# A change to a kernel

A Trainium2 kernel in raw Bass. Each change is traced through the code before it is run; then its result is given, and at the end why.

## The inputs

The reference program's inputs, by name, type and shape:

~~~text
x: float32 [8, 1024, 128]
adj: float32 [8, 1024, 1024]
L0_gnn_W1: float32 [5, 128, 256]
L0_gnn_b1: float32 [5, 256]
L0_gnn_W2: float32 [5, 256, 128]
L0_gnn_b2: float32 [5, 128]
L0_gnn_fusion_w: float32 [5]
L1_gnn_epsilon: float32 []
L1_gnn_W1: float32 [128, 512]
L1_gnn_b1: float32 [512]
L1_gnn_rms_weight: float32 [512]
L1_gnn_W2: float32 [512, 128]
L1_gnn_b2: float32 [128]
L2_gnn_gamma: float32 [128]
L2_gnn_beta: float32 [128]
L2_gnn_W_self: float32 [128, 128]
L2_gnn_W_neigh: float32 [128, 128]
L3_gnn_W: float32 [128, 128]
L3_gnn_b: float32 [128]
~~~

## The kernel

This version passes the check below. Parts that the changes do not touch are left out, as marked.

~~~python
from contextlib import ExitStack
import numpy as np
import concourse.bass as bass
from concourse import mybir
B, N, D, HID = 8, 1024, 128, 512
P = 128
NB = N // P
HB = NB // 2
HALF = N // 2
KH = HID // P
G0, T0, S0 = 5, 2, 32
# ... lines 12 to 18 stand in the diff
F32R = mybir.dt.float32r
ALU = mybir.AluOpType
ACT = mybir.ActivationFunctionType
AX = mybir.AxisListType
def cnt(graph, per_graph, c):
    return graph * per_graph + c
def need(eng, sem, value):
    if isinstance(value, int) and value <= 0:
        return
    eng.wait_ge(sem, value)
def build(nc, t_in, out):
    x_d, adjT_d = t_in["x"], t_in["adjT"]
    x0_d = nc.dram_tensor("x_layer0", (T0, P, D), F32).ap()
    with ExitStack() as ctx:
        def sb(name, shape, dt=F32, where=ctx):
            return where.enter_context(nc.sbuf_tensor(name, shape, dt))
        def sem(name):
            return ctx.enter_context(nc.semaphore(name))
# ... lines 37 to 39 left out
        acc3 = [bank("acc3_0"), bank("acc3_1")]
        hid = [bank("hid_0"), bank("hid_1")]
        turn = bank("turn")
        mlp = bank("mlp")
# ... lines 44 to 47 left out
        v1H, v1L = sb("v1H", [P, N], F32R), sb("v1L", [P, N], F32R)
        v2H, v2L = sb("v2H", [P, N], F32R), sb("v2L", [P, N], F32R)
        v3H, v3L = sb("v3H", [P, N], F32R), sb("v3L", [P, N], F32R)
        colT = sb("colT", [P, N])
# ... lines 52 to 60 stand in the diff
        wsum = sb("wsum", [P, D])
        w3 = sb("w3", [P, D])
        ident = sb("ident", [P, P])
        epsH, epsL = sb("epsH", [P, P], F32R), sb("epsL", [P, P], F32R)
        wrms = sb("wrms", [P, HID])
        b2bc, gam, bet, b3bc = sb("b2bc", [P, D]), sb("gam", [P, D]), sb("bet", [P, D]), sb("b3bc", [P, D])
        b1R = sb("b1R", [2, HID], F32R)
        onesR = sb("onesR", [2, P], F32R)
        ones = sb("ones", [P, 1])
# ... lines 70 to 81 stand in the diff
        deg = sb("deg", [P, 16])
        dnz = sb("dnz", [P, 16])
# ... lines 84 to 87 left out
        sc_p = sb("sc_p", [P, 16])
        def sb0(name, shape, dt=F32):
            return sb(name, shape, dt, early)
        with ExitStack() as early:
            xr = sb0("xr", [P, T0, D])
# ... lines 93 to 127 left out
        s0_pe, x0_stored = sem("layer0_pe"), sem("x0_stored")
        c1_mm, g2_mm, out_mm = sem("c1_mm"), sem("g2_mm"), sem("out_mm")
        c1_scaled, c1_relu, g2_copied = sem("c1_scaled"), sem("c1_relu"), sem("g2_copied")
        out_scaled, out_weighted, x0_added = sem("out_scaled"), sem("out_weighted"), sem("x0_added")
        raw_in = [sem(f"raw_in_{s}") for s in range(RS)]
        xm_in, x0_in = sem("x_in"), sem("x_layer0_in")
        hi_ready, lo_ready = sem("hi_ready"), sem("lo_ready")
# ... lines 135 to 142 stand in the diff
        vL = {k: sem(f"v{k}_lo") for k in (1, 2, 3)}
        xb2 = sem("x_plus_b2")
        a1_mm, a2_mm = sem("a1_mm"), sem("a2_mm")
        a3_tile = sem("a3_tile")
        agg_copied, nb_copied, o_copied = sem("agg_copied"), sem("nb_copied"), sem("o_copied")
        agg_copied2, nb_copied2, o_copied2 = sem("agg_copied2"), sem("nb_copied2"), sem("o_copied2")
        w1_mm, turn_mm, w2_mm = sem("w1_mm"), sem("turn_mm"), sem("w2_mm")
        squared, msq, rms, weighted = sem("squared"), sem("mean_square"), sem("rms"), sem("weighted")
        silu_done, sT_copied, x1_done = sem("silu_done"), sem("sT_copied"), sem("x1_done")
        xn_steps, v2_scaled = sem("xn_steps"), sem("v2_scaled")
        xnT_mm, xnT_copied, p1_mm, p1_copied, p2_mm = (sem(s) for s in ("xnT_mm", "xnT_copied", "p1_mm", "p1_copied", "p2_mm"))
        z_done, xz_done, sp_steps, x2_done = sem("z_done"), sem("x_relu_z"), sem("softplus_steps"), sem("x2_done")
        hT_mm, hT_copied, t3_mm, v3_steps = sem("hT_mm"), sem("hT_copied"), sem("t3_mm"), sem("v3_steps")
        oT_mm, o_scaled, x3_done = sem("oT_mm"), sem("o_scaled"), sem("x3_done")
        stored = [sem("stored_0"), sem("stored_1")]
        def xcols(graph, k0, k):
            return X[:, bass.ds((graph % XS) * N + k0 * D, k * D)]
        def tile_cols(graph, j, c0, c):
            return bass.ds(((graph + 1) % 2) * (NB * N) + j * N + c0, c)
        def blk(ap, k):
            return ap[:, k * D:(k + 1) * D]
        def by_block(ap):
            return ap.rearrange("p (k d) -> p k d", d=D)
# ... lines 166 to 169 left out
        def _(sp):
            def load(c):
                for g in range(2):
                    need(sp, stored[g], cnt(c - XS, 16, 16) if not isinstance(c, int) or c >= XS else 0)
# ... lines 174 to 179 stand in the diff
                    sp.wait_ge(x0_in, cnt(c - 1, 16, 16))
                    load_x(c)
# ... lines 182 to 186 left out
            def load_x0(c):
                sp.wait_ge(xm_in, cnt(c, 16, 16))
                sp.dma_start(xcols(c, 0, 1)[0:N0, :],
                             x0_d.rearrange("t (b n) d -> (t b) n d", n=S0)[bass.ds(c, 1), 0:N0, :]
                             .rearrange("a n d -> (a n) d")).then_inc(x0_in, 16)
# ... lines 192 to 200 stand in the diff
            def store(p):
                for g in range(2):
                    sp.wait_ge(x3_done, cnt(p, 2, g + 1))
                    sp.dma_start(out[bass.ds(p, 1), g * HALF:(g + 1) * HALF, :].rearrange("a (k p) d -> p (a k) d", p=P),
                                 by_block(xcols(p, g * HB, HB))).then_inc(stored[g], 16)
# ... lines 206 to 217 left out
        def _(pe):
# ... lines 219 to 265 left out
            def a_tile(graph, acc, which, H, L, j, last_stop):
                if j % HB == 0:
                    pe.wait_ge(vH[which], cnt(graph, 2, j // HB + 1))
                    pe.wait_ge(vL[which], cnt(graph, 2, j // HB + 1))
                for g in range(2):
                    last = split_mm(acc[g][:, :], blk(H, j), blk(L, j), adjH[:, tile_cols(graph, j, g * HALF, HALF)],
                                    adjL[:, tile_cols(graph, j, g * HALF, HALF)], j == 0, last_stop and j == NB - 1)
                    if last_stop and j == NB - 1 and which == 2:
                        last.then_inc(a2_mm, 1)
                return last
            def phase_p(b, p):
# ... lines 277 to 296 left out
                if b is not None:
                    for g in range(2):
                        for k in range(HB):
                            n = g * HB + k
                            last = split_mm(blk(acc12[g], k), blk(v1H, n), blk(v1L, n), epsH[:, :], epsL[:, :],
# ... lines 302 to 308 stand in the diff
                        if s >= 2:
                            pe.wait_ge(weighted, cnt(b, NB, s - 1))
                            pe.wait_ge(squared, cnt(b, NB, s - 1))
                        elif p is not None:
# ... lines 313 to 339 stand in the diff
                        elif p is not None:
                            pe.wait_ge(p1_copied, cnt(p, 2, 2))
# ... lines 342 to 349 stand in the diff
                    if b is not None:
                        pe.wait_ge(deg_steps, cnt(b, 4, 1))
                    else:
                        pe.wait_ge(o_scaled, cnt(p - 1, 2, 2))
                else:
                    pe.wait_ge(hT_copied, cnt(p, 2, g))
                for k in range(HB):
                    last = nc.tensor.transpose(blk(acc3[0], k), blk(t[g], k), ident[:, :])
                last.then_inc(hT_mm, 1)
            def layer3_transform(p, g):
                pe.wait_ge(hT_copied, cnt(p, 2, g + 1))
                if g == 1:
                    pe.wait_ge(v3_steps, cnt(p, 4, 1))
                for k in range(HB):
                    last = mm(blk(acc3[1], k), blk(fT, k), w3[:, :], start=True, stop=True)
                last.then_inc(t3_mm, 1)
            def xn_turn(b, g):
                pe.wait_ge(xn_steps, cnt(b, 4, 2 * g + 2))
                pe.wait_ge(weighted, cnt(b, NB, NB - 1 + g))
                pe.wait_ge(squared, cnt(b, NB, NB - 1 + g))
                for k in range(HB):
                    last = nc.tensor.transpose(blk(hid[g], k), blk(xn, k), ident[:, :])
                last.then_inc(xnT_mm, 1)
            def xn_self(b, g):
                pe.wait_ge(xnT_copied, cnt(b, 2, g + 1))
                if g == 0:
                    pe.wait_ge(sT_copied, cnt(b, NB, NB))
                else:
                    pe.wait_ge(x1_done, cnt(b, NB, NB))
                for k in range(HB):
# ... lines 380 to 400 stand in the diff
            phase_r(0, None)
            with pe.Fori(1, B) as i:
                phase_p(i, i - 1)
# ... lines 404 to 409 left out
        def _(act):
# ... lines 411 to 431 left out
            def split_hi(c, j):
                act.wait_ge(raw_in[j % RS], cnt(c, 16 * (NB // RS), 16 * (j // RS + 1)))
                if not isinstance(c, int) or c >= 2:
                    act.wait_ge(a3_tile, cnt(c - 2, NB, j + 1))
                if j == 0 and (not isinstance(c, int) or c >= 1):
                    act.wait_ge(deg_steps, cnt(c - 1, 4, 3))
                a(adjH[:, tile_cols(c, j, 0, N)], raw[:, j % RS, :], ACT.Copy,
                  accum_out=deg[:, NB + j:NB + j + 1]).then_inc(hi_ready, 1)
            def layer0():
# ... lines 441 to 445 left out
                for tt in range(T0):
                    a(gt1[:, tt, 0:HALF], acc3[tt][:, :], ACT.Copy)
                    a(gt1[:, tt, HALF:], hid[tt][:, 0:P], ACT.Copy).then_inc(s0_act, 1)
                for q in range(T0 * G0):
                    act.wait_ge(c1_scaled, q + 1)
                    a(h10[:, q % 2, :], h10[:, q % 2, :], ACT.Relu).then_inc(c1_relu, 1)
                    act.wait_ge(g2_mm, q + 1)
                    need(act, out_mm, q - 1)
                    a(gt2[:, q % 2, :], turn[:, 0:E0], ACT.Copy).then_inc(g2_copied, 1)
# ... lines 455 to 465 stand in the diff
                        act.wait_ge(p1_mm, cnt(p, 2, g + 1))
                        a(z[g][:, :], p1_bank[g][:, :], ACT.Copy).then_inc(p1_copied, 1)
                    for g in range(2):
                        act.wait_ge(xz_done, cnt(p, 2, g + 1))
                        a(z[g][:, :], z[g][:, :], ACT.Abs).then_inc(sp_steps, 1)
                    for g in range(2):
                        act.wait_ge(sp_steps, cnt(p, 6, 1 + g))
                        a(z[g][:, :], z[g][:, :], ACT.Exp, scale=-1.0).then_inc(sp_steps, 1)
                    for g in range(2):
                        act.wait_ge(sp_steps, cnt(p, 6, 3 + g))
                        a(z[g][:, :], z[g][:, :], ACT.Ln, bias=1.0).then_inc(sp_steps, 1)
                    relu("ln3", p, 0)
                if b is not None:
                    act.wait_ge(a1_mm, cnt(b, 2, 1))
                    if p is not None:
                        act.wait_ge(p2_mm, cnt(p, 2, 2))
                    a(colT[:, 0:HALF], acc12[0][:, :], ACT.Copy).then_inc(agg_copied, 1)
# ... lines 483 to 492 stand in the diff
                            act.wait_ge(msq, cnt(b, NB, s - 1))
                        if not isinstance(b, int) or b or s:
# ... lines 495 to 521 stand in the diff
                    act.wait_ge(t3_mm, cnt(p, 2, 1))
                else:
# ... lines 524 to 555 stand in the diff
                    a(colT[:, 0:HALF], acc12[0][:, :], ACT.Copy).then_inc(nb_copied, 1)
            layer0()
            for g in range(2):
                relu("ln1", 0, g)
                v_hi(1, v1H, 0, g, relu_done["ln1"], cnt(0, 2, g + 1))
# ... lines 561 to 574 left out
        def _(dve):
# ... lines 576 to 646 left out
            def weights():
# ... lines 648 to 654 left out
                v.tensor_tensor(b1lo[:, :], b1r2[:, :], b1hi[:, :].bitcast(F32), ALU.subtract).then_inc(const_ready, 1)
                dve.wait_ge(const_ready, 3)
                v.tensor_tensor(epsL[:, :], epsI[:, :], epsH[:, :].bitcast(F32), ALU.subtract)
                v.tensor_scalar(b1lo[:, :], b1lo[:, :], ident[0:2, 1:2], None, ALU.mult).then_inc(const_ready, 1)
                dve.wait_ge(const_ready, 4)
                v.scalar_tensor_tensor(b1R[:, :], b1hi[:, :].bitcast(F32), ident[0:2, 0:1], b1lo[:, :],
# ... lines 661 to 692 stand in the diff
                return lambda k: blk(t[g], k)
            def degrees(b, p):
                if p is not None:
                    v.tensor_copy(sc_p[:, :], sc_b[:, :])
                dve.wait_ge(rs_mm, cnt(b, 1, 1))
                v.tensor_copy(deg[:, 0:NB], acc3[0][:, 0:NB]).then_inc(deg_steps, 1)
# ... lines 699 to 702 left out
                v.tensor_scalar(dnz[:, NB:], deg[:, NB:], 0.0, -1.0, ALU.not_equal, ALU.mult).then_inc(deg_steps, 1)
                dve.wait_ge(deg_steps, cnt(b, 4, 2))
                v.tensor_tensor(dsafe[:, :], deg[:, :], dz[:, :], ALU.add).then_inc(deg_steps, 1)
# ... lines 706 to 712 stand in the diff
                    v.tensor_copy(sc_p[:, :], sc_b[:, :]).then_inc(sc_p_last, 1)
                    dve.wait_ge(sc_p_last, 1)
                if p is not None:
                    if b is not None:
                        dve.wait_ge(deg_steps, cnt(b, 4, 2))
                    for g in range(2):
                        dve.wait_ge(p1_copied, cnt(p, 2, g + 1))
                        dve.wait_ge(p2_mm, cnt(p, 2, g + 1))
                        for k in range(HB):
                            n = g * HB + k
                            last = v.scalar_tensor_tensor(blk(z[g], k), blk(hid[g], k), sc_p[:, NB + n:NB + n + 1],
                                                          blk(z[g], k), ALU.mult, ALU.add)
                        last.then_inc(z_done, 1)
                        dve.wait_ge(z_done, cnt(p, 2, g + 1))
                        v.scalar_tensor_tensor(xcols(p, g * HB, HB), z[g][:, :], 0.0, xcols(p, g * HB, HB),
# ... lines 728 to 756 stand in the diff
                        dve.wait_ge(v3_steps, cnt(p, 4, 2 * g + 1))
                        for k in range(HB):
# ... lines 759 to 861 stand in the diff
        def _(pool):
            gp = nc.gpsimd
            def pw(dst, src, n):
                return gp.tensor_tensor(dst, src, power[:, 0:n], ALU.pow)
            def add_rows(c, j):
                pool.wait_ge(raw_in[j % RS], cnt(c, 16 * (NB // RS), 16 * (j // RS + 1)))
                n = 2 * (NB - 1)
                for h in range(2):
                    cols = slice(h * HALF, (h + 1) * HALF)
                    if j == 1:
                        if h == 0:
                            pool.wait_ge(raw_in[0], cnt(c, 16 * (NB // RS), 16))
                            if not isinstance(c, int) or c >= 1:
                                pool.wait_ge(rs_mm, cnt(c - 1, 1, 1))
                        first = raw[:, 0, cols]
# ... lines 877 to 906 stand in the diff
                        e = s % 2
# ... lines 908 to 934 stand in the diff
            pool.wait_ge(const_ready, 1)
            pool.wait_ge(s0_dve, 6)
            pw(rs0[:, :], ve0[:, :], T0).then_inc(s0_pool, 1)
            pool.wait_ge(s0_dve, 7)
# ... lines 939 to 960 stand in the diff
    def laid(a):
# ... lines 962 to 964 left out
    graph = np.arange(P) // S0
    member = np.stack([np.isin(node, g) for g in GROUPS], 1)
    mask = member[:, None, :] & member[None, :, :] & (graph[:, None] == graph[None, :])[:, :, None]
    arrays = {
# ... lines 969 to 978 left out
        "w2": np.asarray(inputs["L1_gnn_W2"]).reshape(KH, P, D).transpose(1, 0, 2).reshape(P, KH * D),
        "w3T": np.asarray(inputs["L3_gnn_W"]).T,
        "L1_gnn_epsilon": np.asarray(inputs["L1_gnn_epsilon"]).reshape(1),
    }
# ... lines 983 to 989 stand in the diff
    build(nc, t_in, out)
    return run(nc, [arrays], core_ids=[0]).results[0]["out"]
~~~

## The check

Each version is built for the chip and then run in the instruction-level simulator with its race detector on. The run must end, and the outputs must be finite and agree with the reference within bounds. A version can fail by a data race, a semaphore race, a deadlock, NaN or inf, wrong values, a read of memory that it has not written, or a refusal by the build. The simulator fills memory that was never written with NaN and refuses most reads of bytes that still belong to an earlier tile.

## Change 1, to the kernel above

~~~diff
--- before.py
+++ after.py
@@ -12,7 +12,7 @@
 E0 = 256
 N0 = 25
 XS = 3
-RS = 2
+RS = 4
 GROUPS = [list(range(25)), [0, 1, 2, 3, 4, 5, 6, 7, 8], [0, 9, 10, 11, 12, 13, 14], [6, 7, 8, 12, 13, 14],
           [3, 4, 5, 9, 10, 11]]
 F32 = mybir.dt.float32
@@ -52,9 +52,10 @@
         xn = sb("xn", [P, HALF])
         fT = sb("fT", [P, HALF])
         t = [sb("t_0", [P, HALF]), sb("t_1", [P, HALF])]
-        u = sb("u", [P, HALF])
+        t1 = [sb("t1_0", [P, HALF]), sb("t1_1", [P, HALF])]
+        u = [sb("u_0", [P, HALF]), sb("u_1", [P, HALF])]
         sT = sb("sT", [P, HALF])
-        z = [sT, u]
+        z = u
         w1 = sb("w1", [P, HID])
         w2 = sb("w2", [P, HID])
         wneigh = sb("wneigh", [P, D])
@@ -70,12 +71,14 @@
         eps = sb("eps", [P, 1])
         power = sb("power", [P, 16])
         stat6 = sb("stat6", [P, HB, 6])
-        mv = [sb("mv_0", [P, HB, 2]), sb("mv_1", [P, HB, 2])]
-        veps = [sb("veps_0", [P, HB]), sb("veps_1", [P, HB])]
-        rstd = [sb("rstd_0", [P, HB]), sb("rstd_1", [P, HB])]
+        ln = ["ln1", "ln2a", "ln2b", "ln3"]
+        def small(name, *shape):
+            return {k: [sb(f"{name}_{k}_{g}", [P, *shape]) for g in range(2)] for k in ln}
+        mv, negmean, veps = small("mv", HB, 2), small("negmean", HB), small("veps", HB)
+        rstd, shift = small("rstd", HB), small("shift", HB)
+        tick = sb("tick", [P, 2])
         junk = sb("junk", [P, HID], mybir.dt.bfloat16)
         ss = sb("ss", [P, 2])
-        tick = sb("tick", [P, 2])
         rms_eps = sb("rms_eps", [P, 1])
         sse = sb("sse", [P, 2])
         rrms = sb("rrms", [P, 2])
@@ -135,8 +138,9 @@
         summed = sem("summed")
         sc_p_last = sem("sc_p_last")
         rs_mm, deg_steps, deg_pow = sem("rs_mm"), sem("deg_steps"), sem("deg_pow")
-        ln = ["ln1", "ln2a", "ln2b", "ln3"]
         ln_steps = {k: sem(k + "_steps") for k in ln}
+        pow_done = {k: sem(k + "_pow") for k in ln}
+        xn_normed = sem("xn_normed")
         ln_rstd = {k: sem(k + "_rstd") for k in ln}
         relu_done = {k: sem(k + "_relu") for k in ("ln1", "ln2a", "ln3")}
         vH = {k: sem(f"v{k}_hi") for k in (1, 2, 3)}
@@ -174,6 +178,8 @@
                 if isinstance(c, int) and c == 0:
                     load_x(c)
                     load_tiles(c)
+                    sp.wait_ge(x0_added, T0 * G0)
+                    sp.dma_start(x0_d.rearrange("t p d -> p t d"), xr[:]).then_inc(x0_stored, 16)
                     sp.wait_ge(x0_stored, 16)
                     load_x0(c)
                 else:
@@ -192,9 +198,10 @@
             def load_tiles(c):
                 for j in range(NB):
                     if j >= RS:
-                        sp.wait_ge(summed, cnt(c, 2 * (NB - 1), 2 * max(j - RS, 1)))
-                    else:
-                        need(sp, summed, cnt(c, 2 * (NB - 1), 2 * (j - RS + 1)) if not isinstance(c, int) or c else 0)
+                        sp.wait_ge(lo_ready, cnt(c, NB, (j - RS) // 2 * 2 + 2))
+                    elif j == 0 and (not isinstance(c, int) or c):
+                        sp.wait_ge(lo_ready, cnt(c - 1, NB, NB))
+                        sp.wait_ge(rs_mm, cnt(c - 1, 1, 1))
                     sp.dma_start(raw[:, j % RS, :],
                                  adjT_d[bass.ds(c, 1), j * P:(j + 1) * P, :].rearrange("a p n -> p (a n)")
                                  ).then_inc(raw_in[j % RS], 16)
@@ -302,7 +309,7 @@
                                             False, k == HB - 1)
                         last.then_inc(a1_mm, 1)
             def phase_q(b, p):
-                for s in range(NB + HB - 1):
+                for s in range(NB + 3):
                     if b is not None and s < NB:
                         if s % HB == 0:
                             pe.wait_ge(agg_copied if s == 0 else agg_copied2, cnt(b, 1, 1))
@@ -313,27 +320,22 @@
                             pe.wait_ge(z_done, cnt(p, 2, s + 1))
                         mm(hid[s % 2][:, :], blk(colT, s), w1[:, :], start=True, stop=False)
                         mm(hid[s % 2][:, :], onesR[:, :], b1R[:, :], start=False, stop=True).then_inc(w1_mm, 1)
-                    if p is not None and s < 2:
-                        layer3_turn(b, p, s)
-                    if p is not None and 1 <= s < 3:
-                        layer3_transform(p, s - 1)
-                    if p is not None and s >= HB - 1:
-                        j = s - (HB - 1)
-                        if j == 0:
-                            pe.wait_ge(v3_steps, cnt(p, 4, 4))
-                        a_tile(p, acc3, 3, v3H, v3L, j, True).then_inc(a3_tile, 1)
-                    if b is not None and 1 <= s <= NB:
-                        k = s - 1
+                    if p is not None and s in (1, 3):
+                        layer3_turn(b, p, s // 2)
+                    if p is not None and s in (2, 4):
+                        layer3_transform(p, s // 2 - 1)
+                    if b is not None and 2 <= s <= NB + 1:
+                        k = s - 2
                         pe.wait_ge(silu_done, cnt(b, NB, k + 1))
                         if k >= 1:
                             pe.wait_ge(sT_copied, cnt(b, NB, k))
                         elif p is not None:
                             pe.wait_ge(p1_copied, cnt(p, 2, 1))
                         for h in range(KH):
-                            last = nc.tensor.transpose(blk(turn, h), blk(u, h), ident[:, :])
+                            last = nc.tensor.transpose(blk(turn, h), blk(u[k % 2], h), ident[:, :])
                         last.then_inc(turn_mm, 1)
-                    if b is not None and 2 <= s <= NB + 1:
-                        k = s - 2
+                    if b is not None and s >= 3:
+                        k = s - 3
                         pe.wait_ge(sT_copied, cnt(b, NB, k + 1))
                         if k >= 1:
                             pe.wait_ge(x1_done, cnt(b, NB, k))
@@ -342,8 +344,6 @@
                         for h in range(KH):
                             last = mm(mlp[:, 0:D], blk(sT, h), blk(w2, h), start=(h == 0), stop=(h == KH - 1))
                         last.then_inc(w2_mm, 1)
-                    if b is not None and s == NB + 2:
-                        xn_turn(b, 0)
             def layer3_turn(b, p, g):
                 pe.wait_ge(relu_done["ln3"], cnt(p, 2, g + 1))
                 if g == 0:
@@ -380,21 +380,27 @@
                     last = mm(blk(p1_bank[g], k), blk(fT, k), wsum[:, :], start=True, stop=True)
                 last.then_inc(p1_mm, 1)
             def phase_r(b, p):
-                if b is not None:
-                    xn_self(b, 0)
+                if p is not None:
+                    pe.wait_ge(v3_steps, cnt(p, 4, 4))
+                    for j in range(NB):
+                        a_tile(p, acc3, 3, v3H, v3L, j, True).then_inc(a3_tile, 1)
+                if b is not None:
+                    xn_turn(b, 0)
                 for j in range(NB):
                     if b is not None:
                         a_tile(b, acc12, 2, v2H, v2L, j, True)
+                        if j == 0:
+                            xn_self(b, 0)
                     if p is not None and j == 1:
                         for g in range(2):
                             pe.wait_ge(o_copied if g == 0 else o_copied2, cnt(p, 1, 1))
                             for k in range(HB):
                                 last = nc.tensor.transpose(blk(acc3[g], k), blk(colT, g * HB + k), ident[:, :])
                             last.then_inc(oT_mm, 1)
-                    if b is not None and j == HB - 1:
+                    if b is not None and j == NB - 3:
                         xn_turn(b, 1)
-                    if b is not None and j == HB:
-                        xn_self(b, 1)
+                if b is not None:
+                    xn_self(b, 1)
             layer0()
             phase_p(0, None)
             phase_q(0, None)
@@ -455,11 +461,15 @@
                     if q < NB:
                         split_hi(0, q)
             def relu(kind, graph, g):
-                act.wait_ge(ln_steps[kind], cnt(graph, 8, 4 * g + 4))
-                a(t[g][:, :], t[g][:, :], ACT.Relu).then_inc(relu_done[kind], 1)
+                act.wait_ge(ln_rstd[kind], cnt(graph, 2, g + 1))
+                dst = t1[g] if kind == "ln1" else t[g]
+                for k in range(HB):
+                    last = a(blk(dst, k), xcols(graph, g * HB + k, 1), ACT.Relu, scale=rstd[kind][g][:, k:k + 1],
+                             bias=shift[kind][g][:, k:k + 1])
+                last.then_inc(relu_done[kind], 1)
             def v_hi(which, H, graph, g, ready, value):
                 act.wait_ge(ready, value)
-                a(H[:, g * HALF:(g + 1) * HALF], t[g][:, :], ACT.Copy).then_inc(vH[which], 1)
+                a(H[:, g * HALF:(g + 1) * HALF], (t1 if which == 1 else t)[g][:, :], ACT.Copy).then_inc(vH[which], 1)
             def phase_p(b, p):
                 if p is not None:
                     for g in range(2):
@@ -483,10 +493,7 @@
                 if p is not None:
                     relu("ln3", p, 1)
             def phase_q(b, p, c):
-                for s in range(NB + HB - 1):
-                    if p is not None and s in (0, 1):
-                        if s == 0:
-                            turn3_copy(p, 0)
+                for s in range(NB + 2):
                     if b is not None and s < NB:
                         act.wait_ge(w1_mm, cnt(b, NB, s + 1))
                         if s >= 2:
@@ -495,27 +502,24 @@
                             act.wait_ge(squared, cnt(b, NB, s))
                         a(junk[:, :], hid[s % 2][:, :], ACT.Square, scale=HID ** -0.5,
                           accum_out=ss[:, s % 2:s % 2 + 1]).then_inc(squared, 1)
-                    if p is not None and s == 1:
-                        turn3_copy(p, 1)
+                    if p is not None and s in (1, 3):
+                        turn3_copy(p, s // 2)
                     if b is not None and 1 <= s <= NB:
                         k = s - 1
                         act.wait_ge(rms, cnt(b, NB, k + 1))
                         act.wait_ge(weighted, cnt(b, NB, k + 1))
-                        a(u[:, :], u[:, :], ACT.Silu, scale=rrms[:, k % 2:k % 2 + 1]).then_inc(silu_done, 1)
-                    if p is not None and s in (2, 3):
-                        v_hi(3, v3H, p, s - 2, v3_steps, cnt(p, 4, 2 * (s - 2) + 2))
-                    if c is not None and s >= HB:
-                        split_hi(c, s - HB)
-                    if b is not None and 1 <= s <= NB:
-                        k = s - 1
+                        a(u[k % 2][:, :], u[k % 2][:, :], ACT.Silu, scale=rrms[:, k % 2:k % 2 + 1]).then_inc(silu_done, 1)
+                    if p is not None and s in (3, 5):
+                        g = s // 2 - 1
+                        v_hi(3, v3H, p, g, v3_steps, cnt(p, 4, 2 * g + 2))
+                    if b is not None and 2 <= s <= NB + 1:
+                        k = s - 2
                         act.wait_ge(turn_mm, cnt(b, NB, k + 1))
                         if k >= 1:
                             act.wait_ge(w2_mm, cnt(b, NB, k))
                         a(sT[:, :], turn[:, :], ACT.Copy).then_inc(sT_copied, 1)
-                    if b is not None and s == 7:
-                        relu("ln2a", b, 0)
-                if b is not None:
-                    v_hi(2, v2H, b, 0, v2_scaled, cnt(b, 2, 1))
+                if b is not None:
+                    relu("ln2a", b, 0)
             def turn3_copy(p, g):
                 act.wait_ge(hT_mm, cnt(p, 2, g + 1))
                 if g == 1:
@@ -524,32 +528,39 @@
                     act.wait_ge(p1_mm, cnt(p, 2, 2))
                 a(fT[:, :], acc3[0][:, :], ACT.Copy).then_inc(hT_copied, 1)
             def phase_r(b, p, c):
-                if b is not None:
-                    act.wait_ge(xnT_mm, cnt(b, 2, 1))
-                    if p is not None:
-                        act.wait_ge(t3_mm, cnt(p, 2, 2))
-                    a(fT[:, :], hid[0][:, :], ACT.Copy).then_inc(xnT_copied, 1)
+                if c is not None:
+                    for j in range(2):
+                        split_hi(c, j)
+                if b is not None:
+                    v_hi(2, v2H, b, 0, v2_scaled, cnt(b, 2, 1))
+                    relu("ln2a", b, 1)
+                if c is not None:
+                    for j in range(2, NB - 2):
+                        split_hi(c, j)
                 if p is not None:
                     act.wait_ge(a3_tile, cnt(p, NB, NB))
                     if b is not None:
                         act.wait_ge(w1_mm, cnt(b, NB, NB))
                     a(colT[:, 0:HALF], acc3[0][:, :], ACT.Copy).then_inc(o_copied, 1)
+                if b is not None:
+                    act.wait_ge(xnT_mm, cnt(b, 2, 1))
+                    if p is not None:
+                        act.wait_ge(t3_mm, cnt(p, 2, 2))
+                    a(fT[:, :], hid[0][:, :], ACT.Copy).then_inc(xnT_copied, 1)
+                if c is not None:
+                    split_hi(c, NB - 2)
+                if b is not None:
+                    v_hi(2, v2H, b, 1, v2_scaled, cnt(b, 2, 2))
                 if c is not None:
                     split_hi(c, NB - 1)
-                if b is not None:
-                    relu("ln2a", b, 1)
-                if c is not None:
-                    relu("ln1", c, 0)
-                    v_hi(1, v1H, c, 0, relu_done["ln1"], cnt(c, 2, 1))
-                if b is not None:
-                    v_hi(2, v2H, b, 1, v2_scaled, cnt(b, 2, 2))
+                    for g in range(2):
+                        relu("ln1", c, g)
+                    for g in range(2):
+                        v_hi(1, v1H, c, g, relu_done["ln1"], cnt(c, 2, g + 1))
+                if b is not None:
                     act.wait_ge(xnT_mm, cnt(b, 2, 2))
                     act.wait_ge(p1_mm, cnt(b, 2, 1))
                     a(fT[:, :], hid[1][:, :], ACT.Copy).then_inc(xnT_copied, 1)
-                if c is not None:
-                    relu("ln1", c, 1)
-                    v_hi(1, v1H, c, 1, relu_done["ln1"], cnt(c, 2, 2))
-                if b is not None:
                     act.wait_ge(a2_mm, cnt(b, 2, 1))
                     if p is not None:
                         act.wait_ge(oT_mm, cnt(p, 2, 2))
@@ -661,32 +672,29 @@
                                        ALU.mult, ALU.add).then_inc(const_ready, 1)
             def split_lo(c, j):
                 dve.wait_ge(hi_ready, cnt(c, NB, j + 1))
+                if j < RS and j % 2:
+                    dve.wait_ge(summed, cnt(c, 2 * (NB - 1), 2 * j))
                 cols = tile_cols(c, j, 0, N)
                 v.tensor_tensor(adjL[:, cols], raw[:, j % RS, :], adjH[:, cols].bitcast(F32), ALU.subtract
                                 ).then_inc(lo_ready, 1)
-            def norm(kind, graph, g, source):
+            def stats(kind, graph, g, source):
                 steps = ln_steps[kind]
                 v.tensor_copy(tick[:, 0:1], power[:, 0:1])
                 for k in range(HB):
                     last = v.bn_stats(stat6[:, k, :], source(k))
                 last.then_inc(steps, 1)
-                dve.wait_ge(steps, cnt(graph, 8, 4 * g + 1))
+                dve.wait_ge(steps, cnt(graph, 6, 3 * g + 1))
                 v.tensor_copy(tick[:, 1:2], power[:, 0:1])
                 for k in range(HB):
-                    last = v.bn_aggr(mv[g][:, k, :], stat6[:, k, :])
+                    last = v.bn_aggr(mv[kind][g][:, k, :], stat6[:, k, :])
                 last.then_inc(steps, 1)
-                dve.wait_ge(steps, cnt(graph, 8, 4 * g + 2))
-                v.tensor_scalar(veps[g][:, :], mv[g][:, :, 1], 1e-5, None, ALU.add).then_inc(steps, 1)
-            def norm_scale(kind, graph, g, source):
-                dve.wait_ge(ln_rstd[kind], cnt(graph, 2, g + 1))
-                for k in range(HB):
-                    last = v.tensor_scalar(blk(t[g], k), source(k), mv[g][:, k, 0:1], rstd[g][:, k:k + 1],
-                                           ALU.subtract, ALU.mult)
-                last.then_inc(ln_steps[kind], 1)
+                dve.wait_ge(steps, cnt(graph, 6, 3 * g + 2))
+                v.tensor_scalar(negmean[kind][g][:, :], mv[kind][g][:, :, 0], -1.0, None, ALU.mult)
+                v.tensor_scalar(veps[kind][g][:, :], mv[kind][g][:, :, 1], 1e-5, None, ALU.add).then_inc(steps, 1)
             def v_lo(which, H, L, graph, g):
                 dve.wait_ge(vH[which], cnt(graph, 2, g + 1))
                 cols = slice(g * HALF, (g + 1) * HALF)
-                v.tensor_tensor(L[:, cols], t[g][:, :], H[:, cols].bitcast(F32), ALU.subtract).then_inc(vL[which], 1)
+                v.tensor_tensor(L[:, cols], (t1 if which == 1 else t)[g][:, :], H[:, cols].bitcast(F32), ALU.subtract).then_inc(vL[which], 1)
             def xsrc(graph, g):
                 return lambda k: xcols(graph, g * HB + k, 1)
             def tsrc(g):
@@ -706,7 +714,7 @@
             def degrees_end(b):
                 dve.wait_ge(deg_pow, cnt(b, 1, 1))
                 v.tensor_tensor(sc_b[:, :], dpow[:, :], dnz[:, :], ALU.mult).then_inc(deg_steps, 1)
-            def phase_p(b, p):
+            def phase_p(b, p, c):
                 if b is not None:
                     degrees(b, p)
                 elif p is not None:
@@ -728,29 +736,37 @@
                                                ALU.max, ALU.add).then_inc(xz_done, 1)
                 if b is not None:
                     degrees_end(b)
+                if c is not None:
+                    for g in range(2):
+                        stats_1(c, g)
                 if p is not None:
                     for g in range(2):
                         dve.wait_ge(sp_steps, cnt(p, 6, 5 + g))
                         v.tensor_tensor(xcols(p, g * HB, HB), xcols(p, g * HB, HB), z[g][:, :], ALU.add
                                         ).then_inc(x2_done, 1)
                         dve.wait_ge(x2_done, cnt(p, 2, g + 1))
-                        norm("ln3", p, g, xsrc(p, g))
-                        norm_scale("ln3", p, g, xsrc(p, g))
+                        stats("ln3", p, g, xsrc(p, g))
                 if b is not None:
                     dve.wait_ge(a1_mm, cnt(b, 2, 2))
                     if p is not None:
                         dve.wait_ge(p2_mm, cnt(p, 2, 2))
                     v.tensor_copy(colT[:, HALF:], acc12[1][:, :]).then_inc(agg_copied2, 1)
             def phase_q(b, p, c):
-                for s in range(NB + HB - 1):
+                for s in range(NB + 3):
                     if b is not None and s < NB:
                         dve.wait_ge(w1_mm, cnt(b, NB, s + 1))
-                        if s >= 1:
-                            dve.wait_ge(turn_mm, cnt(b, NB, s))
+                        if s >= 2:
+                            dve.wait_ge(turn_mm, cnt(b, NB, s - 1))
                         dve.wait_ge(squared, cnt(b, NB, s + 1))
-                        v.tensor_tensor(u[:, :], hid[s % 2][:, :], wrms[:, :], ALU.mult).then_inc(weighted, 1)
-                    if p is not None and s in (1, 2):
-                        g = s - 1
+                        v.tensor_tensor(u[s % 2][:, :], hid[s % 2][:, :], wrms[:, :], ALU.mult).then_inc(weighted, 1)
+                    if b is not None and s >= 3:
+                        k = s - 3
+                        dve.wait_ge(w2_mm, cnt(b, NB, k + 1))
+                        if k == 0:
+                            dve.wait_ge(xb2, cnt(b, 1, 1))
+                        v.tensor_tensor(xcols(b, k, 1), xcols(b, k, 1), mlp[:, 0:D], ALU.add).then_inc(x1_done, 1)
+                    if p is not None and s in (2, 4):
+                        g = s // 2 - 1
                         dve.wait_ge(t3_mm, cnt(p, 2, g + 1))
                         v.tensor_tensor(by_block(t[g][:, :]), by_block(acc3[1][:, :]), over_blocks(b3bc), ALU.add
                                         ).then_inc(v3_steps, 1)
@@ -759,103 +775,105 @@
                             n = g * HB + k
                             last = v.tensor_scalar(blk(t[g], k), blk(t[g], k), sc_p[:, n:n + 1], None, ALU.mult)
                         last.then_inc(v3_steps, 1)
-                    if p is not None and s in (2, 3):
-                        v_lo(3, v3H, v3L, p, s - 2)
-                    if b is not None and 2 <= s <= NB + 1:
-                        k = s - 2
-                        dve.wait_ge(w2_mm, cnt(b, NB, k + 1))
-                        if k == 0:
-                            dve.wait_ge(xb2, cnt(b, 1, 1))
-                        v.tensor_tensor(xcols(b, k, 1), xcols(b, k, 1), mlp[:, 0:D], ALU.add).then_inc(x1_done, 1)
-                    if c is not None and s >= HB:
-                        split_lo(c, s - HB)
-                    if b is not None and s == 6:
+                    if p is not None and s in (3, 5):
+                        v_lo(3, v3H, v3L, p, s // 2 - 1)
+                    if b is not None and s == 7:
                         dve.wait_ge(x1_done, cnt(b, NB, HB))
-                        norm("ln2a", b, 0, xsrc(b, 0))
-                        norm_scale("ln2a", b, 0, xsrc(b, 0))
-                    if b is not None and s == 8:
-                        xn_norm(b, 0)
-                    if b is not None and s == 10:
-                        xn_scale(b, 0)
+                        stats("ln2a", b, 0, xsrc(b, 0))
             def xn_norm(b, g):
                 dve.wait_ge(relu_done["ln2a"], cnt(b, 2, g + 1))
-                norm("ln2b", b, g, tsrc(g))
-                norm_scale("ln2b", b, g, tsrc(g))
+                stats("ln2b", b, g, tsrc(g))
+            def xn_norm_scale(b, g):
+                dve.wait_ge(ln_rstd["ln2b"], cnt(b, 2, g + 1))
+                for k in range(HB):
+                    last = v.tensor_scalar(blk(t[g], k), blk(t[g], k), mv["ln2b"][g][:, k, 0:1],
+                                           rstd["ln2b"][g][:, k:k + 1], ALU.subtract, ALU.mult)
+                last.then_inc(xn_normed, 1)
             def xn_scale(b, g):
                 dve.wait_ge(xn_steps, cnt(b, 4, 2 * g + 2))
                 for k in range(HB):
                     n = g * HB + k
                     last = v.tensor_scalar(blk(t[g], k), blk(xn, k), sc_b[:, n:n + 1], None, ALU.mult)
                 last.then_inc(v2_scaled, 1)
+            def output(b, p, g):
+                dve.wait_ge(oT_mm, cnt(p, 2, g + 1))
+                if b is not None:
+                    dve.wait_ge(turn_mm, cnt(b, NB, NB))
+                s_in = sc_p[:, g * HB:(g + 1) * HB].unsqueeze(2).broadcast_to([P, HB, D])
+                v.scalar_tensor_tensor(by_block(z[g][:, :]), by_block(acc3[g][:, :]), 0.0, s_in,
+                                       ALU.max, ALU.mult).then_inc(o_scaled, 1)
+                dve.wait_ge(o_scaled, cnt(p, 2, g + 1))
+                v.tensor_tensor(xcols(p, g * HB, HB), xcols(p, g * HB, HB), z[g][:, :], ALU.add
+                                ).then_inc(x3_done, 1)
             def phase_r(b, p, c):
+                if b is not None:
+                    xn_norm(b, 0)
+                    dve.wait_ge(x1_done, cnt(b, NB, NB))
+                    stats("ln2a", b, 1, xsrc(b, 1))
+                    xn_norm_scale(b, 0)
+                if c is not None:
+                    split_lo(c, 0)
+                    split_lo(c, 1)
+                if b is not None:
+                    xn_scale(b, 0)
+                    xn_norm(b, 1)
+                    v_lo(2, v2H, v2L, b, 0)
+                if c is not None:
+                    split_lo(c, 2)
+                if b is not None:
+                    xn_norm_scale(b, 1)
+                if c is not None:
+                    split_lo(c, 3)
+                    split_lo(c, 4)
+                if b is not None:
+                    xn_scale(b, 1)
+                if c is not None:
+                    split_lo(c, 5)
                 if p is not None:
                     dve.wait_ge(a3_tile, cnt(p, NB, NB))
                     if b is not None:
                         dve.wait_ge(w1_mm, cnt(b, NB, NB))
                     v.tensor_copy(colT[:, HALF:], acc3[1][:, :]).then_inc(o_copied2, 1)
                 if b is not None:
-                    v_lo(2, v2H, v2L, b, 0)
-                if b is not None:
-                    dve.wait_ge(x1_done, cnt(b, NB, NB))
-                    norm("ln2a", b, 1, xsrc(b, 1))
-                    norm_scale("ln2a", b, 1, xsrc(b, 1))
-                if c is not None:
-                    ln1(c, 0)
-                if b is not None:
-                    xn_norm(b, 1)
+                    v_lo(2, v2H, v2L, b, 1)
+                if c is not None:
+                    split_lo(c, 6)
+                if p is not None:
+                    output(b, p, 0)
+                if c is not None:
+                    split_lo(c, 7)
+                if p is not None:
+                    output(b, p, 1)
                 if c is not None:
                     v_lo(1, v1H, v1L, c, 0)
-                    split_lo(c, NB - 1)
-                if p is not None:
-                    for g in range(2):
-                        dve.wait_ge(oT_mm, cnt(p, 2, g + 1))
-                        if b is not None and g == 0:
-                            dve.wait_ge(w2_mm, cnt(b, NB, NB))
-                        if b is not None and g == 1:
-                            dve.wait_ge(turn_mm, cnt(b, NB, NB))
-                        s_in = sc_p[:, g * HB:(g + 1) * HB].unsqueeze(2).broadcast_to([P, HB, D])
-                        v.scalar_tensor_tensor(by_block(z[g][:, :]), by_block(acc3[g][:, :]), 0.0, s_in,
-                                               ALU.max, ALU.mult).then_inc(o_scaled, 1)
-                        dve.wait_ge(o_scaled, cnt(p, 2, g + 1))
-                        v.tensor_tensor(xcols(p, g * HB, HB), xcols(p, g * HB, HB), z[g][:, :], ALU.add
-                                        ).then_inc(x3_done, 1)
-                        if b is not None and g == 0:
-                            xn_scale(b, 1)
-                elif b is not None:
-                    xn_scale(b, 1)
-                if b is not None:
-                    v_lo(2, v2H, v2L, b, 1)
-                if c is not None:
-                    ln1(c, 1)
                     v_lo(1, v1H, v1L, c, 1)
                 if b is not None:
                     dve.wait_ge(a2_mm, cnt(b, 2, 2))
                     if p is not None:
                         dve.wait_ge(oT_mm, cnt(p, 2, 2))
                     v.tensor_copy(colT[:, HALF:], acc12[1][:, :]).then_inc(nb_copied2, 1)
-            def ln1(c, g):
+            def stats_1(c, g):
                 if g == 0:
                     dve.wait_ge(x0_in, cnt(c, 16, 16))
-                norm("ln1", c, g, xsrc(c, g))
-                norm_scale("ln1", c, g, xsrc(c, g))
+                stats("ln1", c, g, xsrc(c, g))
             setup()
             layer0()
             weights()
             for g in range(2):
-                ln1(0, g)
+                stats_1(0, g)
             for g in range(2):
                 v_lo(1, v1H, v1L, 0, g)
-            phase_p(0, None)
+            phase_p(0, None, 1)
             phase_q(0, None, 1)
             phase_r(0, None, 1)
             with dve.Fori(1, B - 1) as i:
-                phase_p(i, i - 1)
+                phase_p(i, i - 1, i + 1)
                 phase_q(i, i - 1, i + 1)
                 phase_r(i, i - 1, i + 1)
-            phase_p(B - 1, B - 2)
+            phase_p(B - 1, B - 2, None)
             phase_q(B - 1, B - 2, None)
             phase_r(B - 1, B - 2, None)
-            phase_p(None, B - 1)
+            phase_p(None, B - 1, None)
             phase_q(None, B - 1, None)
             phase_r(None, B - 1, None)
         @block.gpsimd
@@ -877,30 +895,37 @@
                     else:
                         pool.wait_ge(summed, cnt(c, n, 2 * (j - 2) + h + 1))
                         first = rowsum[:, cols]
-                    if h == 1:
-                        pool.wait_ge(lo_ready, cnt(c, NB, j + 1))
                     gp.tensor_tensor(rowsum[:, cols], first, raw[:, j % RS, cols], ALU.add).then_inc(summed, 1)
             def rstd_of(kind, graph, g):
-                pool.wait_ge(ln_steps[kind], cnt(graph, 8, 4 * g + 3))
-                pw(rstd[g][:, :], veps[g][:, :], HB).then_inc(ln_rstd[kind], 1)
+                pool.wait_ge(ln_steps[kind], cnt(graph, 6, 3 * g + 3))
+                pw(rstd[kind][g][:, :], veps[kind][g][:, :], HB).then_inc(pow_done[kind], 1)
+                pool.wait_ge(pow_done[kind], cnt(graph, 2, g + 1))
+                gp.tensor_tensor(shift[kind][g][:, :], negmean[kind][g][:, :], rstd[kind][g][:, :], ALU.mult
+                                 ).then_inc(ln_rstd[kind], 1)
             def affine(b, g):
-                pool.wait_ge(ln_steps["ln2b"], cnt(b, 8, 4 * g + 4))
+                pool.wait_ge(xn_normed, cnt(b, 2, g + 1))
                 if g == 1:
                     pool.wait_ge(xnT_mm, cnt(b, 2, 1))
                     pool.wait_ge(v2_scaled, cnt(b, 2, 1))
                 gp.tensor_tensor(by_block(xn[:, :]), by_block(t[g][:, :]), over_blocks(gam), ALU.mult).then_inc(xn_steps, 1)
                 pool.wait_ge(xn_steps, cnt(b, 4, 2 * g + 1))
                 gp.tensor_tensor(by_block(xn[:, :]), by_block(xn[:, :]), over_blocks(bet), ALU.add).then_inc(xn_steps, 1)
-            def phase_p(b, p):
+            def phase_p(b, p, c):
                 if b is not None:
                     pool.wait_ge(deg_steps, cnt(b, 4, 3))
                     pw(dpow[:, :], dsafe[:, :], 16).then_inc(deg_pow, 1)
+                if c is not None:
+                    rstd_of("ln1", c, 0)
+                    rstd_of("ln1", c, 1)
                 if p is not None:
                     rstd_of("ln3", p, 0)
                     rstd_of("ln3", p, 1)
+                if c is not None:
+                    for j in range(1, RS):
+                        add_rows(c, j)
             def phase_q(b, p, c):
-                for s in range(NB + HB - 1):
-                    if b is not None and s < NB:
+                for s in range(NB):
+                    if b is not None:
                         pool.wait_ge(squared, cnt(b, NB, s + 1))
                         if s >= 2:
                             pool.wait_ge(silu_done, cnt(b, NB, s - 1))
@@ -908,27 +933,25 @@
                         gp.tensor_tensor(sse[:, e:e + 1], ss[:, e:e + 1], rms_eps[:, :], ALU.add).then_inc(msq, 1)
                         pool.wait_ge(msq, cnt(b, NB, s + 1))
                         pw(rrms[:, e:e + 1], sse[:, e:e + 1], 1).then_inc(rms, 1)
-                    if b is not None and s == 6:
-                        rstd_of("ln2a", b, 0)
-                    if b is not None and s == 8:
-                        rstd_of("ln2b", b, 0)
-                        affine(b, 0)
-                    if c is not None and s >= HB + 1:
-                        add_rows(c, s - HB)
+                if b is not None:
+                    rstd_of("ln2a", b, 0)
             def phase_r(b, p, c):
                 if b is not None:
+                    rstd_of("ln2b", b, 0)
                     rstd_of("ln2a", b, 1)
-                if c is not None:
-                    rstd_of("ln1", c, 0)
+                    affine(b, 0)
                 if b is not None:
                     rstd_of("ln2b", b, 1)
+                if c is not None:
+                    add_rows(c, RS)
+                if b is not None:
                     affine(b, 1)
                 if c is not None:
-                    add_rows(c, NB - 1)
-                    rstd_of("ln1", c, 1)
+                    for j in range(RS + 1, NB):
+                        add_rows(c, j)
                     plus_b2(c)
             def plus_b2(c):
-                pool.wait_ge(ln_steps["ln1"], cnt(c, 8, 8))
+                pool.wait_ge(relu_done["ln1"], cnt(c, 2, 2))
                 gp.tensor_tensor(by_block(xcols(c, 0, NB)), by_block(xcols(c, 0, NB)), over_blocks(b2bc, NB), ALU.add
                                  ).then_inc(xb2, 1)
             gp.memset(adj0[:], 0.0).then_inc(s0_pool, 1)
@@ -939,22 +962,20 @@
             pw(dg0[:, 3, :], dg0[:, 2, :], T0 * G0).then_inc(s0_pool, 1)
             for j in range(1, NB):
                 add_rows(0, j)
-            pool.wait_ge(x0_added, T0 * G0)
-            gp.dma_start(x0_d.rearrange("t p d -> p t d"), xr[:]).then_inc(x0_stored, 16)
             rstd_of("ln1", 0, 0)
             rstd_of("ln1", 0, 1)
             plus_b2(0)
-            phase_p(0, None)
+            phase_p(0, None, 1)
             phase_q(0, None, 1)
             phase_r(0, None, 1)
             with pool.Fori(1, B - 1) as i:
-                phase_p(i, i - 1)
+                phase_p(i, i - 1, i + 1)
                 phase_q(i, i - 1, i + 1)
                 phase_r(i, i - 1, i + 1)
-            phase_p(B - 1, B - 2)
+            phase_p(B - 1, B - 2, None)
             phase_q(B - 1, B - 2, None)
             phase_r(B - 1, B - 2, None)
-            phase_p(None, B - 1)
+            phase_p(None, B - 1, None)
 def kernel(**inputs):
     import concourse.bacc as bacc
     from concourse.bass_utils import run_bass_kernel_spmd as run
@@ -983,7 +1004,7 @@
     for name in ("L0_gnn_fusion_w", "L1_gnn_W1", "L1_gnn_b1", "L1_gnn_rms_weight", "L1_gnn_b2", "L2_gnn_gamma",
                  "L2_gnn_beta", "L2_gnn_W_self", "L2_gnn_W_neigh", "L3_gnn_b"):
         arrays[name] = np.asarray(inputs[name])
-    nc = bacc.Bacc("TRN2", target_bir_lowering=False, num_devices=1)
+    nc = bacc.Bacc("TRN2", target_bir_lowering=False, num_devices=1, dynamic_dma_scratch_size=1024)
     arrays = {f"in_{k}": laid(a) for k, a in arrays.items()}
     t_in = {k[3:]: nc.dram_tensor(k, a.shape, F32, kind="ExternalInput").ap() for k, a in arrays.items()}
     out = nc.dram_tensor("out", x.shape, F32, kind="ExternalOutput").ap()
~~~

### Trace

1. Hunks in order.
- `RS` 2 to 4: `raw` slots and `raw_in` semaphores become four.
- `t1`, two `u` buffers; `z = u` replaces `[sT, u]`.
- Per-kind `mv`, `negmean`, `veps`, `rstd`, `shift`.
- `pow_done`, `xn_normed` added.
- SP: the `x0_d` store moves here from Pool; `load_tiles` gates on `lo_ready` and `rs_mm`.
- PE: phase_q has 11 trips, u[k%2]; the layer-3 aggregation and `xn_turn(b,0)` move to phase_r; `xn_self(b,1)` goes last.
- ACT: `relu` takes X with scale and bias; phase_q and phase_r are reordered.
- DVE: `norm` becomes `stats`; `stats_1(c)` moves to phase_p; a new `output`; phase_r is reordered.
- Pool: `shift` product, `add_rows` j=1..3 in phase_p, `plus_b2` waits on `relu_done`.
- DMA scratch size 1024.

2. Are the four raw slots refilled safely? For graph c, j=4 and 5 wait for `lo_ready` 8c+2, j=6 and 7 for 8c+4. `split_lo` at j=1 first waits `summed` 14c+2, at j=3 14c+6. `add_rows` adds 2 per tile, so 2 covers tiles 0 and 1, and 6 covers tiles 0 to 3. `split_lo` also waits `hi_ready`, so ACT's read is finished. Tiles 4 to 7 are released for c+1 by `lo_ready` 8c+8 and by `rs_mm`, which consumes the finished row sum. All three readers of each slot are covered.

3. Counts for `raw_in`: NB // RS = 2 loads per slot per graph, 32 per graph; tile 7 waits 32c+32 on slot 3. Each slot's two loads are serialised by step 2, so no completion of another load meets the wait.

4. Does `stats_1(c)` in phase_p(b) hang on `x0_in`? `load_x(c)` needs stored(c-3) = stored(b-2), whose `x3_done` comes in phase_r(b-1). That is earlier. The order of `load_x0` and `load_tiles` in the else branch is left out, so nothing is concluded from it.

5. Normalisation: ACT computes Relu(x·rstd + shift), shift = -mean·rstd. The Trainium skill's ScalarE page allows scale and bias as per-partition pointer operands, applied before the function. `rstd_of` writes `rstd`, waits `pow_done`, writes `shift`, and then increments `ln_rstd`, for which `relu` waits. `steps` has three increments per half: 6·graph + 3g + 3 is right. Every new name has a writer before its reader.

6. Is `t1` overwritten too early? `relu("ln1", c, g)` in phase_r(b) follows ACT's wait for `a1_mm(b,1)`; PE's layer-1 aggregation waited for both halves of `vL[1](b)`, so the earlier `v_lo` readers have finished. `plus_b2` waits `relu_done["ln1"]`, so X is not altered under ACT. For `t`, `relu("ln2a", b, 0)` waits for a chain from DVE's stats at s=7, behind `v_lo(3,...)` at s=3. Those writes are ordered.

7. phase_r as a wait graph for a middle graph. PE runs eight a3 tiles, `xn_turn(b,0)`, tile 0 (needs vL[2] 1), `xn_self(b,0)` (needs `xnT_copied` 1), tile 1, oT transposes, tiles to 5, `xn_turn(b,1)`, tiles 6 and 7, `xn_self(b,1)`. ACT splits tiles 0 and 1, makes v2H half 0, relu half 1, splits 2 to 5, copies colT, copies hid[0] to fT. DVE supplies `xn_scale(b,0)` after split_lo 1, and Pool's `affine(b,0)` needs only `xn_normed` 1. Tile 4's load needs `lo_ready` 2, which DVE has given. `affine(b,1)` needs `add_rows(c,4)`, hence that load, and `xnT_mm` 1. No cycle appears in these lines.

8. u double buffer: DVE trip s≥2 waits `turn_mm` s-1, so transposition of chunk s-2 has read u[s%2]. At s=2 that is chunk 0; at s=7, chunk 5. The SiLU output is read by PE after `silu_done` k+1. In phase_p, z[g] is last read by the X add giving `x2_done`, for which DVE waits right after it. Within phase_q the two buffers hold.

9. z is now u[0], u[1] in every phase. DVE's `output(b, p, g)` writes `z[g]` under `o_scaled` and reads it for `x3_done`. The next writer is ACT in phase_p of the following graph: `act.wait_ge(p1_mm, cnt(p, 2, g + 1))`, then `a(z[g][:, :], p1_bank[g][:, :], ACT.Copy)`. What puts `output` before that copy?

10. Before the change, DVE issued the two outputs and only then `v_lo(2, ..., b, 1)`. PE's tiles 4 to 7 wait `vL[2]` 2b+2, so `a2_mm` came after both outputs, and ACT waits `a2_mm(b,1)` at the end of phase_r. That chain carried the order without any wait on `x3_done`.

11. Now `v_lo(2, v2H, v2L, b, 1)` is issued before `split_lo(c, 6)` and `output(b, p, 0)`. Concretely, b=1, p=0. ACT's last waits in phase_r(1): `xnT_mm` 4, `p1_mm` 3, `a2_mm` 3, `oT_mm` 2. In phase_p(2,1) it waits `p1_mm` 3 and writes u[0], then 4 and writes u[1]. `p1_mm` 3 comes from `xn_self(1,0)` after tile 0, needing `xnT_copied` and `sT_copied`; `p1_mm` 4 needs `xnT_copied` 4 and `x1_done` 16. `oT_mm` is PE's production, ahead of output's read. `a2_mm` 3 needs `vL[2]` 4, now ahead of output. None depends on `o_scaled` or `x3_done`.

12. Could another path carry it? ACT's `split_hi(c,7)` needs its load, released at `lo_ready` 4, ahead of output. relu ln1 needs Pool's `ln_rstd` from phase_p. `v_hi(1)` needs ACT's own `relu_done`. `xnT_mm` needs `xn_steps` from Pool's affine, which needs `xn_normed`, ahead of output. DVE's increments after output are `vL[1](c)` and `nb_copied2`, which gate PE's next phase_p; ACT's z copy waits on nothing PE produces there. phase_p's first lines are printed whole, so no hidden wait lies among them. The Trainium skill's architecture page states that engines run in parallel and synchronise only through semaphores.

13. So ACT's write of u[0] and u[1] is unordered with DVE's write and read of the same bytes for graph 0, first at the passage from phase_r(1) to phase_p(2). If DVE lags on `split_lo(c,7)`, ACT's p1 values replace the scaled output. The same gap appears after phase_r(7,6), outside the loop, so a loop edge does not close it everywhere.

14. Remaining places. fT: the second copy waits `p1_mm` 1, the first `t3_mm`. hid[0]: `xn_turn(b,0)` waits `weighted` and `squared` at 7, covering s=6. The SBUF total cannot be formed from the printed lines. The Pool `dma_start` is removed, which suits the small scratch; other Pool DMAs are left out.

15. Weighing: the single fault found is the lost order between `output` and the following ACT copy into `z`. It exists in the dependency graph on every schedule, though in time DVE usually finishes first. A race detector following semaphore order should report it before any wrong value appears. Forecast: a data race on `u`; the doubt is whether a hidden line supplies an order.

Verdict before the run: it fails with a data race (chance of passing: 27 in 100).

### Result

The version failed with a data race.

~~~text
RaceCondition: Single-core race (core 0)
WRITE(u_0) without proper synchronization with prior op READ(u_0) which is DVE instruction #410, but this WRITE is only synchronized with DVE instructions through #407.
Prior Instruction I-3381 : DVE TensorTensor wait:S[o_scaled]>=R[DVE_tmp_2821] out=[dt.float32@X_set:R[DVE_tmp_2836][[3072, 128], [1, 512]]] in=[dt.float32@X_set:R[DVE_tmp_2836][[3072, 128], [1, 512]], dt.float32@u_0_set:[[512, 128], [1, 512]]] op=AluOpType.add  update:S[x3_done]++1
Current Instruction I-1742 : ACT Activation wait:S[p1_mm]>=R[Activation_tmp_1739] out=[dt.float32@u_0_set:[[512, 128], [1, 512]]] in=[dt.float32@turn_set:[[512, 128], [1, 512]], 0, 1, 0] func=ActivationFunctionType.Copy  update:S[p1_copied]++1
~~~

## Trying a fix

Step 13 found this fault. The message's u_0 is z[0]: prior DVE I-3381, #410, is output's add reading it for x3_done; ACT I-1742 copies p1_bank[0] into it, synchronized only through #407. ACT must wait for both x3_done increments before leaving phase_r, where p is never negative.

~~~diff
--- before.py
+++ after.py
@@ -565,4 +565,5 @@
                     if p is not None:
                         act.wait_ge(oT_mm, cnt(p, 2, 2))
+                        act.wait_ge(x3_done, cnt(p, 2, 2))
                     a(colT[:, 0:HALF], acc12[0][:, :], ACT.Copy).then_inc(nb_copied, 1)
             layer0()
~~~

The wait for 2p + 2 puts both output calls before ACT's next writes to z, in the loop and after it. DVE's outputs need hi_ready, oT_mm and turn_mm, all supplied before ACT reaches the wait, so no cycle appears. The next x3_done increments depend on ACT's later work. The remaining risk is a second lost order: the left-out start of PE's phase_p may write acc3[0] while output still reads it. Chance of passing: 66 in 100.

The patched version passed the check.

The run confirms that no race, deadlock or wrong value remains in the check; it was not run on a chip. The patch cures the fault, but holds ACT's first half of the `nb_copied` copy behind both outputs. "ACT must wait for both x3_done increments before leaving phase_r" is false: a wait on `x3_done` in `phase_p`, ahead of the copy into `z`, would also do. The forecast's `acc3[0]` risk was a guess at left-out lines.

## Why change 1 failed

The deciding rule is the message's: a write by one engine needs a semaphore order after another engine's last read of the same bytes. Before the change, `v_lo(2, v2H, v2L, b, 1)` behind both outputs gave that order through `vL[2]` and `a2_mm`.

The Trainium skill's architecture page agrees: engines run in parallel and unsynchronised access to the same memory is a real hazard. A chip could therefore overwrite `u_0` before DVE reads it (not run).

The trace in hindsight. The trace's forecast was right. Steps 9 to 12 decided it: the same pair of lines, and the moved `v_lo` as the cause; step 11's values 3, 4, 2 and 16 recount correctly.

Step 13 is wrong for u[0]: "If DVE lags on `split_lo(c,7)`". `output(b, p, 0)` precedes that call; the split in front of u[0] is `split_lo(c, 6)`, and 7 stands only before u[1].

Step 7's "needs only `xn_normed` 1" names affine's own wait but omits the two `rstd_of` calls ahead of it on Pool's queue; DVE issues their stats before `xn_norm_scale`, so no cycle follows.

Step 12's list of increments after output is complete only for `output(b, p, 1)`, and only within phase_r: behind `output(b, p, 0)` DVE also gives `lo_ready` from `split_lo(c, 7)`, and `o_scaled` and `x3_done` of the second half. No printed wait of the failing version carries these to ACT's copy, so its conclusion stands.

Step 14's "other Pool DMAs are left out" is unsupported: listing and diff together print the whole Pool block, and its only `dma_start` is the one removed.

Step 6 rests on the layer-1 `a_tile` call, which is left out. The first result settles step 15's doubt: no hidden line supplied the order. The patched version passed with that one wait added, so the check found no second fault behind the first.

To carry over. When a change moves an instruction whose semaphore indirectly ordered earlier work on the same engine, list that earlier work and find, for each buffer reused later by another engine, a wait, direct or through other engines, that still covers its last read and its last write.
